# A change to a kernel

A Trainium2 kernel in raw Bass. Each change is traced through the code before it is run; then its result is given, and at the end why.

## The inputs

From the reference program:

~~~python
kernel_name = 'mk_hybrid_d1_jaxref_r4_d6ac92'
~~~

The reference program's inputs, by name, type and shape:

~~~text
L0_attn_a_x: float32 [8, 512, 256]
L0_attn_a_qk_w: float32 [256, 512]
L0_attn_a_qk_b: float32 [512]
L0_attn_a_lepe_w: float32 [3, 256, 256]
L0_attn_a_lepe_b: float32 [256]
L0_attn_b_ln1_w: float32 [256]
L0_attn_b_ln1_b: float32 [256]
L0_attn_b_ln2_w: float32 [256]
L0_attn_b_ln2_b: float32 [256]
L0_attn_b_time_decay: float32 [256]
L0_attn_b_time_first: float32 [256]
L0_attn_b_time_mix_k: float32 [1, 1, 256]
L0_attn_b_time_mix_v: float32 [1, 1, 256]
L0_attn_b_time_mix_r: float32 [1, 1, 256]
L0_attn_b_w_key: float32 [256, 256]
L0_attn_b_w_value: float32 [256, 256]
L0_attn_b_w_recept: float32 [256, 256]
L0_attn_b_w_output: float32 [256, 256]
L0_attn_b_f_time_mix_k: float32 [1, 1, 256]
L0_attn_b_f_time_mix_r: float32 [1, 1, 256]
L0_attn_b_f_w_key: float32 [256, 1024]
L0_attn_b_f_w_recept: float32 [256, 256]
L0_attn_b_f_w_value: float32 [1024, 256]
L0_ffn_gate_w: float32 [8, 256]
L0_ffn_w1: float32 [8, 256, 512]
L0_ffn_w2: float32 [8, 512, 256]
L0_ffn_w3: float32 [8, 256, 512]
~~~

## The kernel

This version passes the check below. Parts that the changes do not touch are left out, as marked.

~~~python
import concourse.bass as bass
# ... lines 2 to 7 stand in the diff
ACT = mybir.ActivationFunctionType
AXX = mybir.AxisListType.X
P = 128
B, N, C = 8, 512, 256
TB = N // P
T = B * TB
KC = C // P
HEADS, HD = 8, C // 8
LT = 3
EX, H = 8, 512
HC = H // P
TOPK = 2
NBLK = TOPK * B * N // P + EX - 1
ROWS = T * P + P
# ... lines 22 to 35 left out
def wait_count(engine, sem, value):
    if isinstance(value, int) and value <= 0:
        return
    engine.wait_ge(sem, value)
def wait_apart(engine, sem, value, passed):
    wait_count(engine, sem, value)
    engine.sem_inc(passed, 1)
class OwnSteps:
    def __init__(self, engine, sem, per_round):
        self.engine, self.sem, self.per_round = engine, sem, per_round
# ... lines 46 to 49 left out
    def link(self, ins, passed=None):
        self.k += 1
        ins.then_inc(self.sem, 1)
        self.engine.wait_ge(self.sem, self.base + self.k)
        if passed is not None:
            self.engine.sem_inc(passed, 1)
# ... lines 56 to 69 left out
def stage_constants(nc, ident, head_mask, block_mask, neg_half, tables):
    with ExitStack() as ctx:
        made = ctx.enter_context(nc.semaphore("const_made"))
        zeros = ctx.enter_context(nc.sbuf_tensor("zeros", [P, C], F32))
        cleared = ctx.enter_context(nc.semaphore("const_cleared"))
        written = ctx.enter_context(nc.semaphore("const_written"))
        block = ctx.enter_context(nc.Block())
        @block.gpsimd
        def _(pool):
            nc.gpsimd.memset(neg_half[:], -0.5).then_inc(made, 1)
            nc.gpsimd.memset(ident[:], 0.0).then_inc(made, 1)
            nc.gpsimd.memset(head_mask[:], 1.0 / N).then_inc(made, 1)
            nc.gpsimd.memset(block_mask[:], 1.0 / float(N) ** 0.5).then_inc(made, 1)
            pool.wait_ge(made, 4)
            nc.gpsimd.affine_select(out=ident[:], in_=ident[:], compare_op=ALU.not_equal, fill=1.0, base=0,
                                    pattern=[[-1, P]], channel_multiplier=1).then_inc(made, 1)
            pair = HD // 2
            nc.gpsimd.affine_select(out=head_mask[:], in_=head_mask[:], compare_op=ALU.is_ge, fill=0.0, base=0,
                                    pattern=[[-pair, HEADS]], channel_multiplier=1).then_inc(made, 1)
            bm = block_mask[:].rearrange("p (g e) -> p g e", e=HD)
            nc.gpsimd.affine_select(out=bm, in_=bm, compare_op=ALU.is_ge, fill=0.0, base=0,
                                    pattern=[[-HD, P // HD], [0, HD]], channel_multiplier=1).then_inc(made, 1)
            pool.wait_ge(made, 7)
            nc.gpsimd.affine_select(out=head_mask[:], in_=head_mask[:], compare_op=ALU.is_ge, fill=0.0,
                                    base=pair - 1, pattern=[[pair, HEADS]], channel_multiplier=-1).then_inc(made, 1)
            nc.gpsimd.affine_select(out=bm, in_=bm, compare_op=ALU.is_ge, fill=0.0, base=HD - 1,
                                    pattern=[[HD, P // HD], [0, HD]], channel_multiplier=-1).then_inc(made, 1)
            pool.wait_ge(made, 9)
        @block.vector
        def _(dve):
            nc.vector.memset(zeros[:], 0.0).then_inc(cleared, 1)
        @block.sync
        def _(sp):
            sp.wait_ge(cleared, 1)
            for table in tables:
# ... lines 105 to 120 stand in the diff
        qk_bias = sb("a_qk_bias", [P, 4])
        lepe_s = sb("a_lepe_s", [P, LT, KC, C])
        lepe_bias = sb("a_lepe_bias", [P, 1, C])
# ... lines 124 to 152 left out
        x0_in, x_in, w_in, wg_in, tab_in = sem("a_x0_in"), sem("a_x_in"), sem("a_w_in"), sem("a_wg_in"), sem("a_tab_in")
        own_dve, own_pool = sem("a_own_dve"), sem("a_own_pool")
        var_ready, rstd_ready, xn_ready = sem("a_var_ready"), sem("a_rstd_ready"), sem("a_xn_ready")
# ... lines 156 to 160 left out
        v_ready, x1_ready = sem("a_v_ready"), sem("a_x1_ready")
# ... lines 162 to 168 stand in the diff
        def round_next(b):
# ... lines 170 to 173 left out
        def _(sp):
            xv = x_dram.rearrange("b (t p) c -> p (b t) c", p=P)
            sp.dma_start(x[:, 0:TB, :], xv[:, 0:TB, :]).then_inc(x0_in, 16)
            sp.dma_start(qk_raw[:], qk_w.rearrange("(k p) n -> p k n", p=P)).then_inc(w_in, 16)
            sp.dma_start(qk_bias[:].rearrange("p (h two) -> p h two", two=2),
                         qk_b.rearrange("(h i two) -> i h two", h=2, two=2)).then_inc(w_in, 16)
            sp.dma_start(x[:, TB:2 * TB, :], xv[:, TB:2 * TB, :]).then_inc(x1_in, 16)
            sp.dma_start(lepe_s[:], lepe_w.rearrange("t (k p) n -> p t k n", p=P)).then_inc(wl_in, 16)
            sp.dma_start(x[:, 2 * TB:, :], xv[:, 2 * TB:, :]).then_inc(x_in, 16)
            def store(b, par):
                sp.wait_ge(x1_ready, 2 * b + 2)
                sp.dma_start(token_rows(x_dram_out, b), sequence_tiles(x, b)).then_inc(x_stored, 16)
                sp.wait_ge(xg_ready, b + 1)
                sp.dma_start(token_rows(normed_dram, b), xg[:]).then_inc(xg_stored, 16)
            over_batches(sp, store)
            sp.wait_ge(x_stored, 16 * B)
            sp.wait_ge(xg_stored, 16 * B)
        @block.scalar
        def _(act):
# ... lines 193 to 214 left out
            act.wait_ge(w_in, 32)
# ... lines 216 to 232 left out
        def _(pool):
            own = OwnSteps(pool, own_pool, 4)
            def rstd(mvt, ready, done):
                own.link(nc.gpsimd.tensor_scalar(mvt[:, :, 1], mvt[:, :, 1], EPS, None, ALU.add))
                nc.gpsimd.tensor_tensor(mvt[:, :, 1], mvt[:, :, 1], neg_half[:, 0:TB], ALU.pow).then_inc(done, 1)
# ... lines 238 to 241 left out
            pool.wait_ge(var_ready, 1)
            rstd(mv, var_ready, rstd_ready)
            pool.wait_ge(tab_in, 48)
            pool.wait_ge(xn_ready, 1)
            add_bias(0)
            own.pad()
# ... lines 248 to 257 stand in the diff
                nc.gpsimd.tensor_tensor(qA[:], el[:, 0:2, :], cos_s[:].to_broadcast([P, 2, N]), ALU.mult)
                nc.gpsimd.tensor_tensor(qB[:, 0, :], el[:, 1, :], nsin_s[:], ALU.mult)
# ... lines 260 to 269 stand in the diff
            over_batches(pool, period)
            own.round(B + 1)
            pool.wait_ge(var2_ready, B)
            rstd(mv2, var2_ready, rstd2_ready)
        @block.vector
        def _(dve):
            own = OwnSteps(dve, own_dve, 8)
# ... lines 277 to 283 stand in the diff
            def normalise(dst, mvt, b, done):
# ... lines 285 to 287 left out
                last.then_inc(done, 1)
# ... lines 289 to 294 left out
            dve.wait_ge(w_in, 32)
# ... lines 296 to 362 left out
        def _(pe):
# ... lines 364 to 391 left out
            def period(b, par):
# ... lines 393 to 411 left out
                if not is_last(b):
                    pe.wait_ge(xn_ready, b + 2)
# ... lines 414 to 441 left out
                        last.then_inc(attn_done, 1)
# ... lines 443 to 449 stand in the diff
            return ctx.enter_context(nc.sbuf_tensor(name, shape, dt))
        def sem(name):
            return ctx.enter_context(nc.semaphore(name))
        top = sb(tag + "r_top", [P, T, 8])
# ... lines 454 to 460 stand in the diff
        rz = sb(tag + "r_rz", [P, T])
# ... lines 462 to 466 left out
        before = sb(tag + "r_before", [P, P])
# ... lines 468 to 472 left out
        endp = sb(tag + "r_endp", [P, EX])
        base = sb(tag + "r_base", [P, EX, 1])
        place = sb(tag + "r_place", [P, EX, T])
# ... lines 476 to 482 stand in the diff
        blk = sb(tag + "r_blk", [P, 2, TOPK, T])
        lane = sb(tag + "r_lane", [P, P])
# ... lines 485 to 491 stand in the diff
        spare = sb(tag + "r_spare", [P, BLOCKS])
# ... lines 493 to 502 stand in the diff
                           allow_small_or_imprecise_dtypes=True).then_inc(made, 1)
            nc.gpsimd.iota(row0[:], pattern=[[P, BLOCKS], [0, EX]], base=0, channel_multiplier=0,
# ... lines 505 to 508 left out
            nc.gpsimd.memset(before[:], 1.0).then_inc(made, 1)
# ... lines 510 to 518 left out
                           allow_small_or_imprecise_dtypes=True).then_inc(made, 1)
# ... lines 520 to 525 stand in the diff
                    pool.wait_ge(sent_used, g - 1)
                ids = token[:, g * CH:(g + 1) * CH].unsqueeze(2).to_broadcast([P, CH, BLOCKS])
# ... lines 528 to 538 stand in the diff
            pe.wait_ge(both_ready, 1)
            m = both[:].rearrange("p e t -> p (e t)")
            nc.tensor.matmul(bank[0][:, 0:EX * T], before[:], m, start=True, stop=True)
            nc.tensor.matmul(bank[1][:, 0:EX * T], ones[:], m, start=True, stop=True).then_inc(count_done, 1)
            out = bank[2][:, 0:2 * BLOCKS]
            for g in range(T // CH):
                pe.wait_ge(row_hot_ready, g + 1)
                pe.wait_ge(scores_sent, g + 1)
                pe.wait_ge(tokens_sent, g + 1)
                for k in range(TOPK):
                    for j in range(CH):
                        first, final = g == k == j == 0, g == T // CH - 1 and k == TOPK - 1 and j == CH - 1
                        last = nc.tensor.matmul(out, row_hot[g % 2][:, k, j, :],
                                                sent[g % 2][:, k, j, :, :].rearrange("p a b -> p (a b)"),
                                                start=first, stop=final)
                last.then_inc(sent_used, 1)
        @block.vector
        def _(dve):
# ... lines 557 to 560 left out
            for t in range(T):
                last = nc.vector.max_index(topi[:, t, :], top[:, t, :], logits[:, t, :])
            nc.vector.tensor_tensor(d2[:], top[:, :, 1], top[:, :, 0], ALU.subtract)
# ... lines 564 to 569 stand in the diff
                last = nc.vector.tensor_tensor(hot[:, k, :, :], idx[:, k:k + 1, :].to_broadcast([P, EX, T]),
# ... lines 571 to 587 stand in the diff
            own.link(nc.vector.tensor_tensor(place[:], incl[:], tot[:], ALU.subtract))
            own.link(nc.vector.tensor_tensor(place[:], place[:], base[:].to_broadcast([P, EX, T]), ALU.add))
            own.link(nc.vector.tensor_tensor(place[:], place[:], bank[0][:, 0:EX * T].rearrange("p (e t) -> p e t", t=T),
                                             ALU.add))
            own.link(nc.vector.tensor_tensor(prod[:], hot[:], place[:].unsqueeze(1).to_broadcast([P, TOPK, EX, T]), ALU.mult))
            own.link(nc.vector.tensor_reduce(posf[:], prod[:].rearrange("p k e t -> p k t e"), AXX, ALU.add))
            own.link(nc.vector.tensor_copy(posi[:, 0], posf[:]))
# ... lines 595 to 605 stand in the diff
                for k in range(TOPK):
                    last = nc.vector.tensor_tensor(
                        block_hot[g % 2][:, k], blk[:, 0, k, tiles].unsqueeze(2).to_broadcast([P, CH, BLOCKS]),
# ... lines 609 to 621 left out
            dve.wait_ge(sent_used, T // CH)
# ... lines 623 to 626 left out
def over_blocks(engine, body):
# ... lines 628 to 630 left out
    with engine.Fori(3, NBLK - 3, 2) as i:
        body(i, 1)
# ... lines 633 to 667 stand in the diff
            return ctx.enter_context(nc.sbuf_tensor(name, shape, dt))
# ... lines 669 to 675 stand in the diff
        y = [sb(tag + f"m_y{i}", [P, C]) for i in range(2)]
        gather_token = [sb(tag + f"m_gather_token{i}", [P, 1], U32) for i in range(2)]
# ... lines 678 to 684 stand in the diff
                                                         sem(tag + "m_xT_ready"), sem(tag + "m_y_evac"))
        block = ctx.enter_context(nc.Block())
        def column(t, i):
            return t[:, bass.ds(i, 1)] if not isinstance(i, int) else t[:, i:i + 1]
        @block.gpsimd
        def _(pool):
# ... lines 691 to 705 stand in the diff
            gather(0, 0)
# ... lines 707 to 717 left out
            pool.wait_ge(added, 16 * NBLK)
        @block.scalar
        def _(act):
            def evacuate_h(i, par):
                act.wait_ge(th_done, i + 1)
                wait_count(act, y_done, i - 1)
                nc.scalar.activation(hT[par][:].rearrange("p k t -> p (k t)"), th_bank[par][:], ACT.Copy).then_inc(th_evac, 1)
            def step(i, par):
                act.wait_ge(a_done, i + 1)
                wait_count(act, h_ready, i - 1)
                nc.scalar.activation(g[par][:], a_bank[par][:], ACT.Silu).then_inc(silu_done, 1)
                if not is_first(i):
                    evacuate_h(i - 1, 1 - par)
            over_blocks(act, step)
            evacuate_h(NBLK - 1, 0)
        @block.vector
        def _(dve):
# ... lines 735 to 741 stand in the diff
                    dve.wait_ge(added, 16 * (i - 1))
                nc.vector.tensor_scalar(y[par][:], y_bank[:, 0:C], column(row_score, i), None, ALU.mult).then_inc(y_evac, 1)
            evacuate_x(0, 0)
            def step(i, par):
                dve.wait_ge(silu_done, i + 1)
                dve.wait_ge(b_done, i + 1)
                wait_count(dve, th_done, i - 1)
                nc.vector.tensor_tensor(h[par][:], g[par][:], b_bank[par][:], ALU.mult).then_inc(h_ready, 1)
# ... lines 750 to 756 left out
        def _(pe):
            def transpose_x(i, par):
                pe.wait_ge(loaded[par], 8 * (i - par) + 16)
                wait_count(pe, xT_ready, i)
# ... lines 761 to 763 left out
            def expert_of(i):
                return pe.value_load(block_expert[0:1, bass.ds(i, 1)] if not isinstance(i, int) else block_expert[0:1, i:i + 1],
# ... lines 766 to 775 stand in the diff
                wait_count(pe, th_evac, i - 1)
                for k in range(HC):
                    last = nc.tensor.transpose(th_bank[par][:, k * P:(k + 1) * P], h[par][:, k * P:(k + 1) * P], ident[:])
                last.then_inc(th_done, 1)
            def down(i, par, e):
                pe.wait_ge(th_evac, i + 1)
                wait_count(pe, y_evac, i)
                for k in range(HC):
                    last = nc.tensor.matmul(y_bank[:, 0:C], hT[par][:, k, :], weights(w2_s, e)[:, k * C:(k + 1) * C],
# ... lines 785 to 801 stand in the diff
                    down(i - 1, 1 - par, expert_of(i - 1))
            over_blocks(pe, step)
            transpose_h(NBLK - 1, 0)
# ... lines 805 to 811 stand in the diff
            return ctx.enter_context(nc.sbuf_tensor("b_" + name, shape, dt))
        def sem(name):
            return ctx.enter_context(nc.semaphore("b_" + name))
# ... lines 815 to 829 left out
        al, be = sb("al", [P, KC, N + 1]), sb("be", [P, KC, N + 1])
# ... lines 831 to 834 left out
        xg, xgT = sb("xg", [P, TB, C]), sb("xgT", [P, KC, N])
        w_in, v_in, prep = sem("w_in"), sem("v_in"), sem("prep")
# ... lines 837 to 845 stand in the diff
        kvr_done, kvr_evac, s_ready, d2_ready, expd = sem("kvr_done"), sem("kvr_evac"), sem("s_ready"), sem("d2_ready"), sem("expd")
        dv_ready, ev_ready, sg_ready, g_ready = sem("dv_ready"), sem("ev_ready"), sem("sg_ready"), sem("g_ready")
        wo_done, xb_ready, xn2_ready, mix2_ready = sem("wo_done"), sem("xb_ready"), sem("xn2_ready"), sem("mix2_ready")
        fk_done, h_relu, h_ready, fr_done = sem("fk_done"), sem("h_relu"), sem("h_ready"), sem("fr_done")
        fs_ready, fs2_ready, vk_done, sum_ready, x3_ready, xg_ready = (sem("fs_ready"), sem("fs2_ready"), sem("vk_done"),
                                                                       sem("sum_ready"), sem("x3_ready"), sem("xg_ready"))
        block = ctx.enter_context(nc.Block())
# ... lines 853 to 873 left out
        def _(sp):
            def load_x(b):
                sp.dma_start(sequence_tiles(x, b), token_rows(x_from, b)).then_inc(x_in[min(b, 2)], 16)
            load_x(0)
            load_x(1)
            for dst, src in ((wk_s, w_key), (wv_s, w_value), (wr_s, w_recept), (wo_s, w_output), (wf_s, f_w_recept),
                             (fk_s, f_w_key), (fv_s, f_w_value)):
                sp.dma_start(dst[:], src.rearrange("(k p) n -> p k n", p=P)).then_inc(w_in, 16)
            for i in range(KC):
                sp.dma_start(gate_s[:, i, :], gate_w[:, i * P:(i + 1) * P].rearrange("e p -> p e"),
                             allow_slow_non_contiguous=True).then_inc(w_in, 16)
            for b in range(2, B):
                load_x(b)
            def store(b):
                sp.wait_ge(x3_ready, b + 1)
                sp.dma_start(token_rows(x_to, b), sequence_tiles(x, b)).then_inc(x_stored, 16)
                sp.wait_ge(xg_ready, b + 1)
                sp.dma_start(token_rows(normed_dram, b), xg[:]).then_inc(xg_stored, 16)
            over_periods(sp, store)
            sp.wait_ge(x_stored, 16 * B)
            sp.wait_ge(xg_stored, 16 * B)
        @block.scalar
        def _(act):
# ... lines 897 to 922 left out
            def exponential(b, step):
# ... lines 924 to 935 left out
                elif step == 4:
                    nc.scalar.activation(e2[:], e2[:], ACT.Exp, scale=-1.0).then_inc(expd, 1)
                else:
                    act.wait_ge(expd, 6 * b + 4)
                    nc.scalar.activation(e1[:], e1[:], ACT.Exp, scale=-1.0).then_inc(expd, 1)
            def hidden(b):
# ... lines 942 to 953 left out
                for h in range(2):
                    act.wait_ge(fr_done, 2 * b + h + 1)
                    nc.scalar.activation(fs[:, h, :], xb_[4 + h][:], ACT.Tanh, scale=0.5).then_inc(fs_ready, 1)
            def gate_part(b):
# ... lines 958 to 963 left out
                nc.scalar.activation(sequence_tiles(logits, b - 1),
                                     tbk[0][:, 0:TB * EX].rearrange("p (t e) -> p t e", e=EX),
                                     ACT.Copy).then_inc(t_emptied, 1)
            def carry(b):
# ... lines 968 to 974 stand in the diff
                last.then_inc(a_ready, 1)
# ... lines 976 to 998 left out
# ... lines 999 to 1005 stand in the diff
            def norm_begun(b, value):
                rstd(mv, var_ready, rstd_ready, b + 1, value)
            def norm_begun1(b, value):
# ... lines 1009 to 1018 stand in the diff
                nc.gpsimd.tensor_tensor(dv[:], d2[:], v[:], ALU.mult).then_inc(dv_ready, 1)
            def entering_value(b):
# ... lines 1021 to 1033 stand in the diff
            norm_begun1(0, 2)
# ... lines 1035 to 1041 left out
            def period(b):
                done = 4 if static(b, 0) else 4 * b + 3
                if static(b, B - 1):
                    done = 4 * (B - 2) + 3 + 2
                rstd(mv2, var2_ready, rstd2_ready, b + 1, done + 1)
                if not static(b, 0):
                    rstd(mvg, varg_ready, rstdg_ready, b, done + 2)
                    done = done + 1
# ... lines 1050 to 1057 left out
                if has_next(b, 2):
                    norm_begun1(b + 2, done + 3)
# ... lines 1060 to 1069 stand in the diff
            rstd(mvg, varg_ready, rstdg_ready, B, 4 * (B - 2) + 3 + 4 + 1)
        @block.vector
        def _(dve):
            f, m_, e_, r_, w_, g_ = (OwnSteps(dve, sm, n) for sm, n in ((own_f, 3), (own_m, 1), (eps_ready, 1), (own_r, 3),
                                                                        (own_w, 1), (own_g, 1)))
            m2 = OwnSteps(dve, sem("own_m2"), 1)
# ... lines 1076 to 1082 stand in the diff
            def normalise(dst, src, mvt):
# ... lines 1084 to 1097 left out
            def begin_xn(b):
                dve.wait_ge(rstd1_ready, b + 1)
                normalise(xn, lambda j: a[:, j, :], lambda j: mv1[:, j, :]).then_inc(xn_ready, 1)
            def mixes(own, src, outs, b, done):
                own.round(b)
                own.link(nc.vector.tensor_tensor(dT[:], src[:, :, 1:N + 1], src[:, :, 0:N], ALU.subtract))
                for dst, m in outs:
# ... lines 1105 to 1107 left out
                    last.then_inc(done, 1)
# ... lines 1109 to 1112 left out
            def exponent_scan(b):
                dve.wait_ge(kvr_evac, 6 * b + 2)
# ... lines 1115 to 1231 left out
        def _(pe):
# ... lines 1233 to 1281 left out
            def period(b):
# ... lines 1283 to 1297 left out
                if has_next(b, 1):
                    pe.wait_ge(kvr_evac, 6 * b + 12)
                else:
                    pe.wait_ge(xb_ready, 2 * b + 2)
                    pe.wait_ge(sum_ready, b)
# ... lines 1303 to 1310 left out
                wait_count(pe, fs_ready, 2 * b)
# ... lines 1312 to 1315 left out
                if has_next(b, 2):
                    pe.wait_ge(xn_ready, b + 3)
# ... lines 1318 to 1321 left out
def build(nc, x_in, qk_w, qk_b, lepe_w, lepe_b, ln1_w, ln1_b, ln2_w, ln2_b, time_decay, time_first, mix_k, mix_v, mix_r,
          w_key, w_value, w_recept, w_output, f_mix_k, f_mix_r, f_w_key, f_w_recept, f_w_value, gate_w, w1, w2, w3,
          cos_t, sin_t, out):
    x_mid = nc.dram_tensor("x_rows", (ROWS, C), F32, kind="Internal").ap()
    normed = nc.dram_tensor("normed_rows", (ROWS, C), F32, kind="Internal").ap()
    with ExitStack() as ctx:
        def sb(name, shape, dt=F32):
            return ctx.enter_context(nc.sbuf_tensor(name, shape, dt))
        logits = sb("logits", [P, T, EX])
        ident = sb("ident", [P, P])
        head_mask = sb("head_mask", [P, HEADS])
# ... lines 1333 to 1346 stand in the diff
        "L0_attn_b_w_key", "L0_attn_b_w_value", "L0_attn_b_w_recept", "L0_attn_b_w_output", "L0_attn_b_f_time_mix_k",
        "L0_attn_b_f_time_mix_r", "L0_attn_b_f_w_key", "L0_attn_b_f_w_recept", "L0_attn_b_f_w_value",
        "L0_ffn_gate_w", "L0_ffn_w1", "L0_ffn_w2", "L0_ffn_w3"]
def kernel(**inputs):
# ... lines 1351 to 1359 left out
    for name, a in [(n, inputs[n]) for n in _INS] + [("rope_cos", _np.cos(angles)), ("rope_sin", _np.sin(angles))]:
        a = _np.ascontiguousarray(a)
        arrays[f"in_{name}"] = a
        args.append(nc.dram_tensor(f"in_{name}", a.shape, _mybir.dt.from_np(a.dtype), kind="ExternalInput").ap())
    args.append(nc.dram_tensor("out_x", (ROWS, C), F32, kind="ExternalOutput").ap())
# ... lines 1365 to 1367 left out
~~~

## The check

Each version is built for the chip and then run in the instruction-level simulator with its race detector on. The run must end, and the outputs must be finite and agree with the reference within bounds. A version can fail by a data race, a semaphore race, a deadlock, NaN or inf, wrong values, a read of memory that it has not written, or a refusal by the build. The simulator fills memory that was never written with NaN and refuses most reads of bytes that still belong to an earlier tile. The race detector takes semaphore waits and drains, with what follows from them, as order. Queue order serves between TensorE's matmuls and transposes, except in the row-tile case below; on another engine it does not order a compute instruction's write after an earlier compute instruction's read, whatever the distance. It also counts as data races, when nothing orders them, two engines on one PSUM bank and 32-partition quadrant, reads included; two matmuls from different row tiles of one tiling mode into one bank and quadrant; and two Pool instructions in which different Q7 cores both read or both write the same 16 partitions, the cores being counted from each operand's start partition. A wait on an engine's compute instruction covers its earlier compute instructions. Most reads of SBUF or PSUM bytes last written under another tensor's name are refused, padding included.

## Change 1, to the kernel above

~~~diff
--- before.py
+++ after.py
@@ -2,6 +2,7 @@
 from concourse import mybir
 from contextlib import ExitStack
 F32 = mybir.dt.float32
+F32R = mybir.dt.float32r
 I32 = mybir.dt.int32
 U32 = mybir.dt.uint32
 ALU = mybir.AluOpType
@@ -105,16 +106,18 @@
                 sp.dma_start(table[T * P:ROWS, :], zeros[:]).then_inc(written, 16)
             sp.wait_ge(written, 16 * len(tables))
 def phase_attention(nc, x_dram, qk_w, qk_b, lepe_w, lepe_b, gate_w, cos_t, sin_t,
-                    normed_dram, x_dram_out, logits, ident, head_mask, block_mask, neg_half, bank):
+                    normed_dram, x_dram_out, logits, ident, head_mask, block_mask, neg_half, bank, passed):
     tb0, tb1, q0, q1, q2, q3, l0, l1 = bank
     q, tbk, lb = [q0, q1, q2, q3], [tb0, tb1], [l0, l1]
     ORDER = (2, 3, 0, 1)
     proj = {2: q0, 3: q1, 0: q2, 1: q3}
+    sems = []
     with ExitStack() as ctx:
         def sb(name, shape, dt=F32):
             return ctx.enter_context(nc.sbuf_tensor(name, shape, dt))
         def sem(name):
-            return ctx.enter_context(nc.semaphore(name))
+            sems.append(nc.alloc_semaphore(name))
+            return sems[-1]
         x = sb("a_x", [P, T, C])
         qk_raw = sb("a_qk_raw", [P, KC, 2 * C])
         qk_s = sb("a_qk_s", [P, KC, 4, P])
@@ -162,7 +165,6 @@
         var2_ready, rstd2_ready, xg_ready = sem("a_var2_ready"), sem("a_rstd2_ready"), sem("a_xg_ready")
         w_ready = sem("a_w_ready")
         x_stored, xg_stored = sem("a_x_stored"), sem("a_xg_stored")
-        passed_dve, passed_pool = sem("a_passed_dve"), sem("a_passed_pool")
         block = ctx.enter_context(nc.Block())
         def round_gate(b):
             return 4 * b - 1 if not (isinstance(b, int) and b == B) else 4 * B - 2
@@ -248,10 +250,10 @@
             def period(b, par):
                 own.round(b + 1)
                 if not is_last(b):
-                    wait_apart(pool, var_ready, b + 2, passed_pool)
+                    wait_apart(pool, var_ready, b + 2, passed["pool"])
                     rstd(mv, var_ready, rstd_ready)
                 if not is_first(b):
-                    wait_apart(pool, var2_ready, b, passed_pool)
+                    wait_apart(pool, var2_ready, b, passed["pool"])
                     rstd(mv2, var2_ready, rstd2_ready)
                 pool.wait_ge(q_ready, b + 1)
                 wait_count(pool, attn_done, 2 * b)
@@ -260,10 +262,10 @@
                 own.link(nc.gpsimd.tensor_tensor(qB[:, 1, :], el[:, 0, :], sin_s[:], ALU.mult))
                 nc.gpsimd.tensor_tensor(qr[:], qA[:], qB[:], ALU.add).then_inc(qr_ready, 1)
                 if not is_last(b):
-                    wait_apart(pool, xn_ready, b + 2, passed_pool)
+                    wait_apart(pool, xn_ready, b + 2, passed["pool"])
                     add_bias(b + 1)
                 for h in range(2):
-                    wait_apart(pool, v_ready, 2 * b + h + 1, passed_pool)
+                    wait_apart(pool, v_ready, 2 * b + h + 1, passed["pool"])
                     xt = x[:, bass.ds(b * TB + 2 * h, 2), :] if not isinstance(b, int) else x[:, b * TB + 2 * h:b * TB + 2 * h + 2, :]
                     nc.gpsimd.tensor_tensor(xt, xt, v[:, h, :, :], ALU.add).then_inc(x1_ready, 1)
                 own.pad()
@@ -277,7 +279,7 @@
             def statistics(bnt, mvt, b, done):
                 for j in range(TB):
                     last = nc.vector.bn_stats(bnt[:, j, :], tile_of(x, b, j))
-                own.link(last, passed_dve)
+                own.link(last, passed["dve"])
                 for j in range(TB):
                     last = nc.vector.bn_aggr(mvt[:, j, :], bnt[:, j, :])
                 last.then_inc(done, 1)
@@ -443,7 +445,9 @@
             over_batches(pe, period)
             gate_transposes(B)
             gate_products(B)
-def phase_route(nc, tag, logits, row_token, row_score, block_expert, bank):
+    nc.clear_and_free_semaphores(sems)
+def phase_route(nc, tag, logits, row_token, row_score, block_expert, weights, bank, passed):
+    w1, w2, w3, up_hi, up_lo, w2_s, w2_in = weights
     BLOCKS = NBLK
     with ExitStack() as ctx:
         def sb(name, shape, dt=F32):
@@ -454,7 +458,6 @@
         topi = sb(tag + "r_topi", [P, T, 8], U32)
         idx = sb(tag + "r_idx", [P, TOPK, T])
         diff = sb(tag + "r_diff", [P, T, EX])
-        prob = sb(tag + "r_prob", [P, T, EX])
         d2 = sb(tag + "r_d2", [P, T])
         p2 = sb(tag + "r_p2", [P, T])
         tot_p = sb(tag + "r_tot_p", [P, T])
@@ -476,7 +479,6 @@
         prod = sb(tag + "r_prod", [P, TOPK, EX, T])
         posf = sb(tag + "r_posf", [P, TOPK, T])
         row0 = sb(tag + "r_row0", [1, BLOCKS, EX])
-        past = sb(tag + "r_past", [1, BLOCKS, EX])
         ebf = sb(tag + "r_ebf", [1, BLOCKS])
         score = sb(tag + "r_score", [P, TOPK, T])
         posi = sb(tag + "r_posi", [P, 2, TOPK, T], I32)
@@ -485,7 +487,7 @@
         blocks = sb(tag + "r_blocks", [P, BLOCKS])
         lane_of = sb(tag + "r_lane_of", [P, 1])
         token = sb(tag + "r_token", [P, T])
-        CH = 4
+        CH = 2
         row_hot = [sb(tag + f"r_row_hot{i}", [P, TOPK, CH, P]) for i in range(2)]
         block_hot = [sb(tag + f"r_block_hot{i}", [P, TOPK, CH, BLOCKS]) for i in range(2)]
         sent = [sb(tag + f"r_sent{i}", [P, TOPK, CH, 2, BLOCKS]) for i in range(2)]
@@ -493,10 +495,35 @@
         own_dve, made, top_ready, exp_done, both_ready, count_done, pos_ready = (
             sem(tag + "r_own_dve"), sem(tag + "r_made"), sem(tag + "r_top_ready"), sem(tag + "r_exp_done"), sem(tag + "r_both_ready"),
             sem(tag + "r_count_done"), sem(tag + "r_pos_ready"))
+        RAW = 4
+        raw = sb(tag + "r_raw", [P, RAW, H])
+        raw_in = [sem(tag + f"r_raw_in{i}") for i in range(RAW)]
+        hi_ready, lo_pool, lo_dve = sem(tag + "r_hi_ready"), sem(tag + "r_lo_pool"), sem(tag + "r_lo_dve")
         row_hot_ready, block_hot_ready, scores_sent, tokens_sent, sent_used = (
             sem(tag + "r_row_hot_ready"), sem(tag + "r_block_hot_ready"), sem(tag + "r_scores_sent"),
             sem(tag + "r_tokens_sent"), sem(tag + "r_sent_used"))
         block = ctx.enter_context(nc.Block())
+        CHUNKS = EX * 2 * KC
+        DVE_TURN = 3
+        def dve_lows(c):
+            return (c + DVE_TURN - 1) // DVE_TURN
+        def low_part(engine, c, done):
+            engine.wait_ge(hi_ready, c + 1)
+            e, n, k = c // (2 * KC), c // KC % 2, c % KC
+            part = slice(k * H, (k + 1) * H)
+            engine.tensor_tensor(up_lo[n][:, e, part], raw[:, c % RAW, :], up_hi[n][:, e, part].bitcast(F32),
+                                 ALU.subtract).then_inc(done, 1)
+        @block.sync
+        def _(sp):
+            for c in range(CHUNKS):
+                if c >= RAW:
+                    before = c - RAW + 1
+                    if dve_lows(before):
+                        sp.wait_ge(lo_dve, dve_lows(before))
+                    if before - dve_lows(before):
+                        sp.wait_ge(lo_pool, before - dve_lows(before))
+                e, n, k = c // (2 * KC), c // KC % 2, c % KC
+                sp.dma_start(raw[:, c % RAW, :], (w1, w3)[n][e, k * P:(k + 1) * P, :]).then_inc(raw_in[c % RAW], 16)
         @block.gpsimd
         def _(pool):
             nc.gpsimd.iota(expert_id[:], pattern=[[1, EX], [0, T]], base=0, channel_multiplier=0,
@@ -520,6 +547,10 @@
             nc.gpsimd.iota(token[:], pattern=[[P, T]], base=-T * P, channel_multiplier=1,
                            allow_small_or_imprecise_dtypes=True).then_inc(made, 1)
             pool.wait_ge(made, 12)
+            lows = [c for c in range(CHUNKS) if c % DVE_TURN]
+            early = len(lows) - T // CH // 2
+            for c in lows[:early]:
+                low_part(nc.gpsimd, c, lo_pool)
             for g in range(T // CH):
                 pool.wait_ge(block_hot_ready, g + 1)
                 if g >= 2:
@@ -528,11 +559,24 @@
                 for k in range(TOPK):
                     last = nc.gpsimd.tensor_tensor(sent[g % 2][:, k, :, 0, :], block_hot[g % 2][:, k, :, :], ids, ALU.mult)
                 last.then_inc(tokens_sent, 1)
+                if g % 2:
+                    low_part(nc.gpsimd, lows[early + g // 2], lo_pool)
         @block.scalar
         def _(act):
+            for e in range(EX):
+                act.dma_start(w2_s[:, e, :].rearrange("p (k c) -> p k c", c=C),
+                              w2[e].rearrange("(k p) c -> p k c", p=P)).then_inc(w2_in, 16)
+            def high_part(c):
+                act.wait_ge(raw_in[c % RAW], 16 * (c // RAW + 1))
+                e, n, k = c // (2 * KC), c // KC % 2, c % KC
+                nc.scalar.activation(up_hi[n][:, e, k * H:(k + 1) * H], raw[:, c % RAW, :], ACT.Copy).then_inc(hi_ready, 1)
+            for c in range(RAW):
+                high_part(c)
             act.wait_ge(top_ready, 1)
-            nc.scalar.activation(prob[:], diff[:], ACT.Exp)
+            nc.scalar.activation(diff[:], diff[:], ACT.Exp)
             nc.scalar.activation(p2[:], d2[:], ACT.Exp).then_inc(exp_done, 1)
+            for c in range(RAW, CHUNKS):
+                high_part(c)
         @block.tensor
         def _(pe):
             pe.wait_ge(made, 8)
@@ -564,6 +608,7 @@
             nc.vector.tensor_tensor(diff[:], logits[:], top[:, :, 0:1].to_broadcast([P, T, EX]),
                                     ALU.subtract).then_inc(top_ready, 1)
             dve.wait_ge(top_ready, 1)
+            low_part(nc.vector, 0, lo_dve)
             own.link(nc.vector.tensor_copy(idx[:], topi[:, :, 0:TOPK].rearrange("p t k -> p k t")))
             dve.wait_ge(made, 8)
             for k in range(TOPK):
@@ -571,17 +616,20 @@
                                                expert_id[:], ALU.is_equal)
             own.link(last)
             nc.vector.tensor_tensor(both[:], hot[:, 0, :, :], hot[:, 1, :, :], ALU.add).then_inc(both_ready, 1)
+            low_part(nc.vector, DVE_TURN, lo_dve)
             dve.wait_ge(exp_done, 1)
-            own.link(nc.vector.tensor_reduce(tot_p[:], prob[:], AXX, ALU.add))
+            own.link(nc.vector.tensor_reduce(tot_p[:], diff[:], AXX, ALU.add))
             own.link(nc.vector.reciprocal(rz[:], tot_p[:]))
             nc.vector.tensor_copy(score[:, 0, :], rz[:])
             nc.vector.tensor_tensor(score[:, 1, :], p2[:], rz[:], ALU.mult)
+            low_part(nc.vector, 2 * DVE_TURN, lo_dve)
             dve.wait_ge(count_done, 1)
             own.link(nc.vector.tensor_copy(tot[:].rearrange("p e t -> p (e t)"), bank[1][:, 0:EX * T]))
             own.link(nc.vector.tensor_tensor_scan(incl[:].rearrange("p e t -> p (e t)"), keep[:],
                                                   tot[:].rearrange("p e t -> p (e t)"), 0.0, ALU.mult, ALU.add))
             own.link(nc.vector.tensor_scalar(counti[:], incl[:, :, T - 1], float(P - 1), None, ALU.add))
             own.link(nc.vector.tensor_scalar(counti[:], counti[:], 7, 7, ALU.arith_shift_right, ALU.logical_shift_left))
+            low_part(nc.vector, 3 * DVE_TURN, lo_dve)
             own.link(nc.vector.tensor_copy(padded[:], counti[:]))
             own.link(nc.vector.tensor_tensor_scan(endp[:], ones_e[:], padded[:], 0.0, ALU.mult, ALU.add))
             nc.vector.tensor_tensor(base[:, :, 0], endp[:], padded[:], ALU.subtract)
@@ -595,11 +643,15 @@
             own.link(nc.vector.tensor_scalar(posi[:, 1], posi[:, 0], P - 1, None, ALU.bitwise_and))
             own.link(nc.vector.tensor_scalar(posi[:, 0], posi[:, 0], 7, None, ALU.arith_shift_right))
             own.link(nc.vector.tensor_copy(blk[:], posi[:]))
-            own.link(nc.vector.tensor_tensor(past[:], row0[:], endp[0:1, :].unsqueeze(1).to_broadcast([1, BLOCKS, EX]), ALU.is_ge))
-            own.link(nc.vector.tensor_reduce(ebf[:], past[:], AXX, ALU.add))
+            low_part(nc.vector, 4 * DVE_TURN, lo_dve)
+            own.link(nc.vector.tensor_tensor(row0[:], row0[:], endp[0:1, :].unsqueeze(1).to_broadcast([1, BLOCKS, EX]), ALU.is_ge))
+            own.link(nc.vector.tensor_reduce(ebf[:], row0[:], AXX, ALU.add))
             own.link(nc.vector.tensor_scalar(block_expert[:], ebf[:], float(EX - 1), None, ALU.min))
             dve.wait_ge(made, 12)
+            late = range(5 * DVE_TURN, CHUNKS, DVE_TURN)
             for g in range(T // CH):
+                if g % 2 and g // 2 < len(late):
+                    low_part(nc.vector, late[g // 2], lo_dve)
                 if g >= 2:
                     dve.wait_ge(sent_used, g - 1)
                 tiles = slice(g * CH, (g + 1) * CH)
@@ -633,35 +685,20 @@
         body(i + 1, 0)
     for i in range(NBLK - 2, NBLK):
         body(i, i % 2)
-def phase_experts(nc, tag, normed_dram, x_dram, w1, w2, w3, logits, ident, bank):
+def phase_experts(nc, tag, normed_dram, x_dram, w1, w2, w3, logits, ident, bank, passed):
     with ExitStack() as ctx:
         def sb(name, shape, dt=F32):
             return ctx.enter_context(nc.sbuf_tensor(tag + name, shape, dt))
-        w1_s, w3_s, w2_s = (sb("w1", [P, EX, KC * H]), sb("w3", [P, EX, KC * H]), sb("w2", [P, EX, HC * C]))
+        up_hi = [sb(f"up_hi{n}", [P, EX, KC * H], F32R) for n in range(2)]
+        up_lo = [sb(f"up_lo{n}", [P, EX, KC * H], F32R) for n in range(2)]
+        w2_s = sb("w2", [P, EX, HC * C])
         row_token = sb("row_token", [P, NBLK], U32)
         row_score = sb("row_score", [P, NBLK])
         block_expert = sb("block_expert", [1, NBLK], I32)
-        w_in = [ctx.enter_context(nc.semaphore(tag + f"w{n}_in")) for n in (1, 2, 3)]
-        load_weights(nc, w1, w2, w3, w1_s, w2_s, w3_s, w_in)
-        phase_route(nc, tag, logits, row_token, row_score, block_expert, bank)
-        phase_blocks(nc, tag, normed_dram, x_dram, w1_s, w2_s, w3_s, w_in, row_token, row_score, block_expert, ident, bank)
-def load_weights(nc, w1, w2, w3, w1_s, w2_s, w3_s, w_in):
-    block = nc.Block()
-    with block:
-        @block.sync
-        def _(sp):
-            for e in range(EX):
-                sp.dma_start(w1_s[:, e, :].rearrange("p (k h) -> p k h", h=H),
-                             w1[e].rearrange("(k p) h -> p k h", p=P)).then_inc(w_in[0], 16)
-            for e in range(EX):
-                sp.dma_start(w2_s[:, e, :].rearrange("p (k c) -> p k c", c=C),
-                             w2[e].rearrange("(k p) c -> p k c", p=P)).then_inc(w_in[1], 16)
-        @block.scalar
-        def _(act):
-            for e in range(EX):
-                act.dma_start(w3_s[:, e, :].rearrange("p (k h) -> p k h", h=H),
-                              w3[e].rearrange("(k p) h -> p k h", p=P)).then_inc(w_in[2], 16)
-def phase_blocks(nc, tag, normed_dram, x_dram, w1_s, w2_s, w3_s, w_in, row_token, row_score, block_expert, ident, bank):
+        w2_in = ctx.enter_context(nc.semaphore(tag + "w2_in"))
+        phase_route(nc, tag, logits, row_token, row_score, block_expert, (w1, w2, w3, up_hi, up_lo, w2_s, w2_in), bank, passed)
+        phase_blocks(nc, tag, normed_dram, x_dram, up_hi, up_lo, w2_s, w2_in, row_token, row_score, block_expert, ident, bank, passed)
+def phase_blocks(nc, tag, normed_dram, x_dram, up_hi, up_lo, w2_s, w2_in, row_token, row_score, block_expert, ident, bank, passed):
     a_bank, b_bank, th_bank, xt_bank, y_bank = bank[0:2], bank[2:4], bank[4:6], bank[6], bank[7]
     with ExitStack() as ctx:
         def sb(name, shape, dt=F32):
@@ -669,7 +706,8 @@
         def sem(name):
             return ctx.enter_context(nc.semaphore(name))
         xs = [sb(tag + f"m_xs{i}", [P, C]) for i in range(2)]
-        xT = [sb(tag + f"m_xT{i}", [P, KC, P]) for i in range(2)]
+        xT_hi = [sb(tag + f"m_xT_hi{i}", [P, KC * P], F32R) for i in range(2)]
+        xT_lo = [sb(tag + f"m_xT_lo{i}", [P, KC * P], F32R) for i in range(2)]
         g = [sb(tag + f"m_g{i}", [P, H]) for i in range(2)]
         h = [sb(tag + f"m_h{i}", [P, H]) for i in range(2)]
         hT = [sb(tag + f"m_hT{i}", [P, HC, P]) for i in range(2)]
@@ -678,7 +716,8 @@
         add_token = [sb(tag + f"m_add_token{i}", [P, 1], U32) for i in range(2)]
         loaded = [sem(tag + f"m_loaded{i}") for i in range(2)]
         added = sem(tag + "m_added")
-        own_pool, passed_pool = sem(tag + "m_own_pool"), sem(tag + "m_passed_pool")
+        own_pool = sem(tag + "m_own_pool")
+        hi_ready = sem(tag + "m_hi_ready")
         a_done, b_done, th_done, xt_done, y_done = (sem(tag + "m_a_done"), sem(tag + "m_b_done"), sem(tag + "m_th_done"),
                                                     sem(tag + "m_xt_done"), sem(tag + "m_y_done"))
         silu_done, th_evac, h_ready, xT_ready, y_evac = (sem(tag + "m_silu_done"), sem(tag + "m_th_evac"), sem(tag + "m_h_ready"),
@@ -691,15 +730,15 @@
             own = OwnSteps(pool, own_pool, 2)
             def gather(i, par):
                 wait_count(pool, xt_done, i - 1)
-                own.link(nc.gpsimd.tensor_copy(gather_token[par][:], column(row_token, i)), passed_pool)
+                own.link(nc.gpsimd.tensor_copy(gather_token[par][:], column(row_token, i)), passed["pool"])
                 nc.gpsimd.indirect_dma_start(xs[par][:], None, normed_dram[:],
                                              bass.IndirectOffsetOnAxis(ap=gather_token[par][:], axis=0)
                                              ).then_inc(loaded[par], 16)
             def add(i, par):
                 pool.wait_ge(y_evac, i + 1)
-                own.link(nc.gpsimd.tensor_copy(add_token[par][:], column(row_token, i)), passed_pool)
+                own.link(nc.gpsimd.tensor_copy(add_token[par][:], column(row_token, i)), passed["pool"])
                 if not is_first(i):
-                    wait_apart(pool, added, 16 * i, passed_pool)
+                    wait_apart(pool, added, 16 * i, passed["pool"])
                 nc.gpsimd.indirect_dma_start(x_dram[:], bass.IndirectOffsetOnAxis(ap=add_token[par][:], axis=0),
                                              y[par][:], None, compute_op=ALU.add).then_inc(added, 16)
             own.round(0)
@@ -735,7 +774,9 @@
             def evacuate_x(i, par):
                 dve.wait_ge(xt_done, i + 1)
                 wait_count(dve, b_done, i - 1)
-                nc.vector.tensor_copy(xT[par][:].rearrange("p k t -> p (k t)"), xt_bank[:, 0:C]).then_inc(xT_ready, 1)
+                nc.vector.tensor_copy(xT_hi[par][:], xt_bank[:, 0:C]).then_inc(hi_ready, 1)
+                dve.wait_ge(hi_ready, i + 1)
+                nc.vector.tensor_tensor(xT_lo[par][:], xt_bank[:, 0:C], xT_hi[par][:].bitcast(F32), ALU.subtract).then_inc(xT_ready, 1)
             def evacuate_y(i, par):
                 dve.wait_ge(y_done, i + 1)
                 if not (isinstance(i, int) and i < 2):
@@ -766,10 +807,13 @@
                                      min_val=0, max_val=EX - 1)
             def weights(w, e):
                 return w[:, bass.ds(e, 1), :].rearrange("p a n -> p (a n)")
-            def up(w, e, par, out, done):
+            def up(n, e, par, out, done):
                 for k in range(KC):
-                    last = nc.tensor.matmul(out[:], xT[par][:, k, :], weights(w, e)[:, k * H:(k + 1) * H],
-                                            start=(k == 0), stop=(k == KC - 1))
+                    hi, lo = (t[par][:, k * P:(k + 1) * P] for t in (xT_hi, xT_lo))
+                    w_hi, w_lo = (weights(w[n], e)[:, k * H:(k + 1) * H] for w in (up_hi, up_lo))
+                    nc.tensor.matmul(out[:], hi, w_hi, start=(k == 0), stop=False)
+                    nc.tensor.matmul(out[:], hi, w_lo, start=False, stop=False)
+                    last = nc.tensor.matmul(out[:], lo, w_hi, start=False, stop=(k == KC - 1))
                 last.then_inc(done, 1)
             def transpose_h(i, par):
                 pe.wait_ge(h_ready, i + 1)
@@ -785,17 +829,16 @@
                                             start=(k == 0), stop=(k == HC - 1))
                 last.then_inc(y_done, 1)
             transpose_x(0, 0)
-            for weight_in in w_in:
-                pe.wait_ge(weight_in, 16 * EX)
+            pe.wait_ge(w2_in, 16 * EX)
             def step(i, par):
                 e = expert_of(i)
                 pe.wait_ge(xT_ready, i + 1)
                 wait_count(pe, silu_done, i - 1)
-                up(w1_s, e, par, a_bank[par], a_done)
+                up(0, e, par, a_bank[par], a_done)
                 if not is_first(i):
                     transpose_h(i - 1, 1 - par)
                 wait_count(pe, h_ready, i - 1)
-                up(w3_s, e, par, b_bank[par], b_done)
+                up(1, e, par, b_bank[par], b_done)
                 if not (isinstance(i, int) and i == NBLK - 1):
                     transpose_x(i + 1, 1 - par)
                 if not is_first(i):
@@ -805,7 +848,7 @@
             down(NBLK - 1, 0, expert_of(NBLK - 1))
 def phase_mix(nc, ln1_w, ln1_b, ln2_w, ln2_b, time_decay, time_first, mix_k, mix_v, mix_r, w_key, w_value, w_recept,
               w_output, f_mix_k, f_mix_r, f_w_key, f_w_recept, f_w_value, gate_w,
-              x_from, normed_dram, x_to, logits, ident, neg_half, bank):
+              x_from, normed_dram, x_to, logits, ident, neg_half, bank, passed):
     tbk, xb_ = bank[0:2], bank[2:8]
     with ExitStack() as ctx:
         def sb(name, shape, dt=F32):
@@ -837,9 +880,9 @@
         x_in = [sem(f"x_in{i}") for i in range(3)]
         x_stored, xg_stored = sem("x_stored"), sem("xg_stored")
         own_f, own_m, own_r, own_w, own_g = (sem(f"own_{n}") for n in "fmrwg")
-        eps_ready, a_ready, xb_added, passed_act = sem("eps_ready"), sem("a_ready"), sem("xb_added"), sem("passed_act")
+        eps_ready, a_ready, xb_added = sem("eps_ready"), sem("a_ready"), sem("xb_added")
         num_scaled, num_summed, num_ready = sem("num_scaled"), sem("num_summed"), sem("num_ready")
-        own_pool, passed_dve, passed_pool = sem("own_pool"), sem("passed_dve"), sem("passed_pool")
+        own_pool = sem("own_pool")
         var_ready, rstd_ready, var1_ready, rstd1_ready = sem("var_ready"), sem("rstd_ready"), sem("var1_ready"), sem("rstd1_ready")
         var2_ready, rstd2_ready, varg_ready, rstdg_ready = sem("var2_ready"), sem("rstd2_ready"), sem("varg_ready"), sem("rstdg_ready")
         xn_ready, t_filled, t_emptied, mix_ready = sem("xn_ready"), sem("t_filled"), sem("t_emptied"), sem("mix_ready")
@@ -968,7 +1011,7 @@
                 wait_count(act, xb_added, b)
                 wait_count(act, xn2_ready, b)
                 act.wait_ge(xn_ready, b + 1)
-                act.sem_inc(passed_act, 1)
+                act.sem_inc(passed["act"], 1)
                 for j in range(TB):
                     stat = tile_of(mv_all, b, j)
                     last = nc.scalar.activation(xb[:, j, :], tile_of(x, b, j), ACT.Identity, bias=stat[:, 0:1], scale=stat[:, 1:2])
@@ -999,7 +1042,7 @@
         @block.gpsimd
         def _(pool):
             def rstd(mvt, ready, done, count, value):
-                wait_apart(pool, ready, count, passed_pool)
+                wait_apart(pool, ready, count, passed["pool"])
                 nc.gpsimd.tensor_scalar(mvt[:, :, 1], mvt[:, :, 1], EPS, None, ALU.add).then_inc(own_pool, 1)
                 pool.wait_ge(own_pool, value)
                 nc.gpsimd.tensor_tensor(mvt[:, :, 1], mvt[:, :, 1], neg_half[:, 0:TB], ALU.pow).then_inc(done, 1)
@@ -1009,10 +1052,10 @@
                 rstd(mv1, var1_ready, rstd1_ready, b + 1, value)
             def gate_scaled(b):
                 wait_count(pool, g_ready, b)
-                wait_apart(pool, kvr_evac, 6 * b + 6, passed_pool)
+                wait_apart(pool, kvr_evac, 6 * b + 6, passed["pool"])
                 nc.gpsimd.tensor_scalar(sg[:], sg[:], 0.5, 0.5, ALU.mult, ALU.add).then_inc(sg_ready, 1)
             def entering_exponent(b):
-                wait_apart(pool, eps_ready, b + 1, passed_pool)
+                wait_apart(pool, eps_ready, b + 1, passed["pool"])
                 nc.gpsimd.tensor_tensor(d2[:], k[:], eps[:, :, 1:N + 1], ALU.subtract).then_inc(d2_ready, 1)
             def decayed_value(b):
                 pool.wait_ge(expd, 6 * b + 1)
@@ -1021,13 +1064,13 @@
                 pool.wait_ge(expd, 6 * b + 5)
                 nc.gpsimd.tensor_tensor(ev[:], e2[:], v[:], ALU.mult).then_inc(ev_ready, 1)
             def numerator(b):
-                wait_apart(pool, num_scaled, b + 1, passed_pool)
-                wait_apart(pool, ev_ready, b + 1, passed_pool)
+                wait_apart(pool, num_scaled, b + 1, passed["pool"])
+                wait_apart(pool, ev_ready, b + 1, passed["pool"])
                 nc.gpsimd.tensor_tensor(dv[:], dv[:], ev[:], ALU.add).then_inc(num_summed, 1)
-                wait_apart(pool, num_summed, b + 1, passed_pool)
+                wait_apart(pool, num_summed, b + 1, passed["pool"])
                 nc.gpsimd.tensor_tensor(dv[:], dv[:], sg[:], ALU.mult).then_inc(num_ready, 1)
             def add_mixed(b):
-                wait_apart(pool, xb_ready, 2 * b + 2, passed_pool)
+                wait_apart(pool, xb_ready, 2 * b + 2, passed["pool"])
                 xt = sequence_tiles(x, b)
                 nc.gpsimd.tensor_tensor(xt, xt, xb[:], ALU.add).then_inc(xb_added, 1)
             norm_begun(0, 1)
@@ -1060,10 +1103,10 @@
                 if has_next(b, 1):
                     entering_value(b + 1)
                     numerator(b + 1)
-                wait_apart(pool, fs_ready, 2 * b + 2, passed_pool)
+                wait_apart(pool, fs_ready, 2 * b + 2, passed["pool"])
                 nc.gpsimd.tensor_scalar(fs[:], fs[:], 0.5, 0.5, ALU.mult, ALU.add).then_inc(fs2_ready, 1)
                 wait_count(pool, xb_added, b + 1)
-                wait_apart(pool, sum_ready, b + 1, passed_pool)
+                wait_apart(pool, sum_ready, b + 1, passed["pool"])
                 xt = sequence_tiles(x, b)
                 nc.gpsimd.tensor_tensor(xt, xt, fs[:].rearrange("p h (t c) -> p (h t) c", c=C), ALU.add).then_inc(x3_ready, 1)
             over_periods(pool, period)
@@ -1076,7 +1119,7 @@
             def statistics(src, bnt, mvt, own, done):
                 for j in range(TB):
                     last = nc.vector.bn_stats(bnt[:, j, :], src(j))
-                own.link(last, passed_dve)
+                own.link(last, passed["dve"])
                 for j in range(TB):
                     last = nc.vector.bn_aggr(mvt[:, j, :], bnt[:, j, :])
                 last.then_inc(done, 1)
@@ -1333,14 +1376,15 @@
         block_mask = sb("block_mask", [P, P])
         neg_half = sb("neg_half", [P, TB])
         bank = [ctx.enter_context(nc.psum_tensor(f"bank{i}", [P, N], F32)) for i in range(8)]
+        passed = {engine: ctx.enter_context(nc.semaphore("passed_" + engine)) for engine in ("dve", "pool", "act")}
         stage_constants(nc, ident, head_mask, block_mask, neg_half, (x_mid, normed, out))
         phase_attention(nc, x_in, qk_w, qk_b, lepe_w, lepe_b, gate_w, cos_t, sin_t, normed, x_mid, logits, ident,
-                        head_mask, block_mask, neg_half, bank)
-        phase_experts(nc, "first_", normed, x_mid, w1, w2, w3, logits, ident, bank)
+                        head_mask, block_mask, neg_half, bank, passed)
+        phase_experts(nc, "first_", normed, x_mid, w1, w2, w3, logits, ident, bank, passed)
         phase_mix(nc, ln1_w, ln1_b, ln2_w, ln2_b, time_decay, time_first, mix_k, mix_v, mix_r, w_key, w_value, w_recept,
                   w_output, f_mix_k, f_mix_r, f_w_key, f_w_recept, f_w_value, gate_w, x_mid, normed, out, logits, ident,
-                  neg_half, bank)
-        phase_experts(nc, "second_", normed, out, w1, w2, w3, logits, ident, bank)
+                  neg_half, bank, passed)
+        phase_experts(nc, "second_", normed, out, w1, w2, w3, logits, ident, bank, passed)
 _INS = ["L0_attn_a_x", "L0_attn_a_qk_w", "L0_attn_a_qk_b", "L0_attn_a_lepe_w", "L0_attn_a_lepe_b",
         "L0_attn_b_ln1_w", "L0_attn_b_ln1_b", "L0_attn_b_ln2_w", "L0_attn_b_ln2_b", "L0_attn_b_time_decay",
         "L0_attn_b_time_first", "L0_attn_b_time_mix_k", "L0_attn_b_time_mix_v", "L0_attn_b_time_mix_r",
~~~

### Trace

**Step 1. Hunks in order.**
- `F32R` is added.
- Attention takes `passed`. Its semaphores come from `alloc_semaphore` and end at `nc.clear_and_free_semaphores(sems)`.
- `passed_dve` and `passed_pool` become shared entries of `passed`.
- `phase_route` drops `prob` and `past`, writes `diff` and `row0` in place, and sets `CH = 2`.
- `phase_route` adds `raw` (4 slots), `raw_in[0..3]`, `hi_ready`, `lo_pool` and `lo_dve`, an SP loader, ACT high parts, and low parts on Pool and DVE.
- ACT now issues the `w2_s` loads. The `load_weights` block is gone, with PE's waits on w1 and w3.
- `phase_blocks` splits `xT` into `xT_hi` and `xT_lo`, adds `m_hi_ready`, and replaces each matmul of `up` with three.
- `phase_mix` and `build` thread `passed` through.

**Step 2. Do the chunk counts cover everything once?** `CHUNKS = 8*2*2 = 32`. DVE takes the multiples of 3: 0, 3, 6, 9 and 12 inline, and `late` = 15, 18, 21, 24, 27, 30 at g = 1, 3, ..., 11, which is 11 in all. Pool has 21 lows. With `T // CH = 16`, `early = 21 - 8 = 13`, and odd g = 1..15 takes indices 13..20. The sum is 32. In chunk 31, e = 7, n = 1, k = 1, so w3[7] rows 128..255 go to columns 512..1023. All 16 slabs of each n are filled.

**Step 3. Can a raw slot be overwritten early?** For c = 4, `before = 1`: `dve_lows(1) = 1`, and the Pool part is 0. For c = 19, `before = 16`: lo_dve ≥ 6 (chunks 0..15) and lo_pool ≥ 10 (1, 2, 4, 5, 7, 8, 10, 11, 13, 14). For c = 31, `before = 28`: 10 and 18. Each low waited for `hi_ready ≥ c+1`, so ACT's read of the slot is covered too. The local name `before` in the SP function does not touch the tensor `before` that PE reads.

**Step 4. Can the DMA increments be confused?** Slot s has its own `raw_in[s]`. Its next load is issued only after the previous chunk's low part, hence after ACT met `16*(c//4+1)`. One transfer per semaphore is in flight, as the Trainium skill (DMA: Bandwidth & Descriptors) asks.

**Step 5. Does the ring of waits close into a deadlock?** ACT runs high 0..3 before `top_ready`, so DVE's lows 0 and 3 can run before `exp_done`. Low 6 needs load 6, which needs chunks 0, 1 and 2; Pool's 1 and 2 depend only on `made` and `hi_ready`.
- Pool's early list ends at 19. Load 19 needs DVE chunk 15, done at DVE g = 1 before any `sent_used` wait. DVE g = 0 prints no wait on Pool's token work, though lines 609 to 621 are left out.
- Pool g = 3 takes chunk 22. Load 22 needs DVE chunk 18, issued at DVE g = 3. DVE g = 2 needs only `sent_used ≥ 1`, thus Pool g = 0.
- DVE g = 9 takes 27. Load 27 needs Pool's 23 (Pool g = 5).
- DVE g = 11 takes 30. Load 30 needs Pool's 26 (Pool g = 9), which needs block_hot 10 and sent_used 8. DVE has signalled the first, and the second needs nothing from g = 11.
- Pool g = 15 takes 31. Load 31 needs DVE's 27.

Every needed chunk comes from a turn that does not wait for the work in need of it, so the ring advances.

**Step 6. In-place `diff` and `row0`.** DVE's write of `diff` is covered by `top_ready`. ACT rewrites `diff`, then signals `exp_done` on the next instruction, whose wait covers the earlier one. DVE then reduces `diff`. `row0` is rewritten once by a linked DVE instruction and reduced after the link. Its Pool writer is ordered as before by `made`; the element positions of input and output are identical.

**Step 7. Does route still fit?** Up weights: 4 × 32768 = 131072; w2: 32768; row tables: 852; globals: 1024+512+32+512+16 = 2096. Printed route tensors, `raw` 8192, row_hot 4096, block_hot 2272 and sent 4544 included, come to 31896. The ten hidden lines can be formed from the names used (`hot`, `both`, `expert_id`, `keep`, `tot`, `incl`, `ones` and three small ones): 7776. The total is 206460 bytes against about 208 KiB. About 6.5 KB remain, if the hidden shapes are those. `phase_blocks` needs less.

**Step 8. Operand rules.** Low parts have SBUF inputs from partition 0, so no quadrants differ. Pool touches no PSUM. `xT_lo` reads one PSUM tensor, `xt_bank`, and one SBUF tensor. Matmul operands are both F32R, written by instructions with F32R output; the fp32 views are only read, under the same tensor. Output is 512 fp32, one bank.

**Step 9. Accumulation and values.** For k = 0 the first matmul has start, and for k = 1 the last has stop; six matmuls form one group in one bank. hi·hi + hi·lo + lo·hi drops only lo·lo. `up(0)` uses w1 and feeds Silu; `up(1)` uses w3. The roles match.

**Step 10. Split evacuation.** `evacuate_x(i)` waits `xt_done ≥ i+1` and `b_done ≥ i-1`, so block i-2's reads of both buffers of that parity are over. DVE waits `hi_ready ≥ i+1` before reading `xT_hi`. `xT_ready` comes on the second instruction; PE's next `transpose_x` waits for it before writing `xt_bank`. Both reads are covered.

**Step 11. Weights across blocks.** PE has no wait on `up_hi` or `up_lo`. They are written in the route Block and read in the next. `row_token` and `logits` cross Blocks in the same manner without a semaphore, so Block ends must carry the ordering. `w2_s` is covered by `16*EX = 128` from eight ACT loads.

**Step 12. The shared `passed` semaphores.** Each is incremented by one engine and no printed line waits on it. Nothing can be met by a wrong increment; a few hundred counts accumulate.

**Step 13. The clear.** The clear follows the closing of the attention Block. The waits on its semaphores are therefore behind that Block's end, and the stores were awaited (`x_stored`, `xg_stored`). The remaining question is whether `w2_in` or `raw_in` could reuse a freed number and be incremented before the clear runs, since no barrier is printed between them. The builder's allocation order and what the clear call includes are not shown, and the Trainium skill does not say. This stays open.

**Step 14. Weighing.** Counts, ring order, slot reuse, space and the split arithmetic hold. The riskiest new access is the SP load into `raw[:, c % RAW, :]`, closed by `sp.wait_ge(lo_dve, dve_lows(before))` with its Pool twin. The remaining risks are a semaphore race at the unfenced clear and, less likely, a space refusal. The forecast is a pass with moderate confidence.

Verdict before the run: it passes the check (chance of passing: 70 in 100).

### Result

The version failed with a semaphore race.

~~~text
SemaphoreRace: SP (I-1460) increments semaphore 114:first_r_raw_in0 from 0 to 16 but is not ordered after Pool (I-1456), which cleared it: on hardware the increment may land before that and be discarded.
~~~

## Trying a fix

Step 13 left this open, and the message confirms it. Pool's I-1456 is the clear; SP's I-1460 adds 16 to semaphore 114, now `first_r_raw_in0`, on completion of the first `raw` load. Every engine needs to wait for a Pool completion after the clear, on a semaphore outside `sems`.

~~~diff
--- before.py
+++ after.py
@@ -447,4 +447,21 @@
             gate_products(B)
     nc.clear_and_free_semaphores(sems)
+    cleared = passed["cleared"]
+    with nc.Block() as block:
+        @block.gpsimd
+        def _(pool):
+            nc.gpsimd.memset(neg_half[:], -0.5).then_inc(cleared, 1)
+        @block.sync
+        def _(sp):
+            sp.wait_ge(cleared, 1)
+        @block.scalar
+        def _(act):
+            act.wait_ge(cleared, 1)
+        @block.vector
+        def _(dve):
+            dve.wait_ge(cleared, 1)
+        @block.tensor
+        def _(pe):
+            pe.wait_ge(cleared, 1)
 def phase_route(nc, tag, logits, row_token, row_score, block_expert, weights, bank, passed):
     w1, w2, w3, up_hi, up_lo, w2_s, w2_in = weights
@@ -1377,5 +1394,5 @@
         neg_half = sb("neg_half", [P, TB])
         bank = [ctx.enter_context(nc.psum_tensor(f"bank{i}", [P, N], F32)) for i in range(8)]
-        passed = {engine: ctx.enter_context(nc.semaphore("passed_" + engine)) for engine in ("dve", "pool", "act")}
+        passed = {engine: ctx.enter_context(nc.semaphore("passed_" + engine)) for engine in ("dve", "pool", "act", "cleared")}
         stage_constants(nc, ident, head_mask, block_mask, neg_half, (x_mid, normed, out))
         phase_attention(nc, x_in, qk_w, qk_b, lepe_w, lepe_b, gate_w, cos_t, sin_t, normed, x_mid, logits, ident,
~~~

The other four engines wait for a Pool instruction queued after the clear, so neither `raw_in` nor `w2_in` can rise before it. The memset rewrites `neg_half` with its own value, after the attention Block's end, and costs no space. One long-lived semaphore is added. The remaining risks are the total of semaphores and a second fault in the routing or split-weight code, which the early stop left untested. Chance of passing: 77 in 100.

The patched version passed the check.

The run confirms the order after the clear; the patched version was not run on a chip. The patch cures the fault. "Every engine needs to wait" is too wide: Pool's own instructions already follow the clear, and only the other four wait. The run did not test the waits apart from the added Block's end. The patch gives up any start of routing by those four engines before the clear, and it adds a repeated memset. No other clear is printed.

## Why change 1 failed

A later increment must be ordered after a clear of its semaphore; the message states the rule. Before the change attention's semaphores came from `nc.semaphore`, and no such clear is printed after the Block. The hazard is real on a chip: engines synchronize only through semaphores (the Trainium skill, The Big Picture), and nothing printed keeps the increment from landing first. Losing the 16 can leave ACT's `high_part(0)` waiting, and the slot's next load waits for chunk 0's low part: by the code, a hang (not run).

The trace in hindsight. Step 13 found the very place and left it "open" because the allocation order was not shown, and step 14 forecast a pass. That order was not needed for the suspicion: freeing permits reuse, the route phase allocates many semaphores next, and the guard `if c >= RAW` leaves SP's first four loads without a wait. The sentence that the clear follows the Block covers only the old waits, not the new increments. With the clear on one engine and no fence after it, the later instructions of every other engine should have counted as unordered with it until a wait puts them after it.

Step 11 assumed that Block ends order engines, which may hold, but the clear stands after attention's Block and before the end of route's, so neither end puts it before SP's first load. The patched version puts a Block of its own there, with a wait on each of the other four engines.

Step 4's statement that each slot has its own semaphore is right but says nothing of the semaphore's state at its first use. Step 7's total rests partly on hidden shapes.

To carry over. When a change clears and frees semaphores between phases, check that every engine that may increment a reused number, or wait on it, is ordered after the clear, beginning with queues whose first instruction has no wait.
